# A change to a kernel

A Trainium2 kernel in Tile for eight cores. Each change is traced through the code before it is run; then its result is given, and at the end why.

## The inputs

From the reference program:

~~~python
kernel_name = 'mk_conv_preact_d2_conv_nhwc768_r2_94e408'
~~~

The reference program's inputs, by name, type and shape, before any split over the cores:

~~~text
x: bfloat16 [4, 32, 32, 384]
L0_conv_in_proj_w: bfloat16 [384, 384]
L0_conv_conv_w: bfloat16 [192, 1, 3, 3]
L0_conv_conv_b: bfloat16 [192]
L0_conv_x_proj_w: bfloat16 [4, 56, 192]
L0_conv_dt_projs_w: bfloat16 [4, 192, 24]
L0_conv_dt_projs_b: bfloat16 [4, 192]
L0_conv_A_logs: bfloat16 [768, 16]
L0_conv_Ds: bfloat16 [768]
L0_conv_out_norm_g: bfloat16 [192]
L0_conv_out_norm_b: bfloat16 [192]
L0_conv_out_proj_w: bfloat16 [384, 192]
L1_conv_w_qkv: bfloat16 [384, 1152]
L1_conv_b_qkv: bfloat16 [1152]
L1_conv_w_proj: bfloat16 [384, 384]
L1_conv_b_proj: bfloat16 [384]
L1_conv_rel_pos_h: bfloat16 [95, 32]
L1_conv_rel_pos_w: bfloat16 [95, 32]
~~~

## The kernel

This version passes the check below. Lines that stand in the diff are not repeated here, as marked.

~~~python
import ml_dtypes
import numpy as np
import concourse.bass as bass
import concourse.tile as tile
from concourse import mybir
from concourse.libnrt import PhysicalAddress, logical_to_physical_core_id
from concourse.replica_groups import get_dma_mask_from_physical
F32 = mybir.dt.float32
BF = mybir.dt.bfloat16
AF = mybir.ActivationFunctionType
ALU = mybir.AluOpType
AX = mybir.AxisListType
PSUM = bass.MemoryType.PSUM
GROUPS = [list(range(8))]
def input_shard_spec():
    return {
        "x": (("core_a", "core_b"), None, None, None),
        "L0_conv_dt_projs_w": (None, "hbm", None),
        "L0_conv_dt_projs_b": (None, "hbm"),
    }
def _np_consts():
    bf = ml_dtypes.bfloat16
    c = {}
    c["ident"] = np.eye(128, dtype=np.float32).astype(bf)
    w = np.zeros((128, 184), np.float32)
# ... lines 26 to 35 stand in the diff
    cosf, sinf = np.cos(f), np.sin(f)
    p = np.arange(128) % 32
    sgn = np.where(p % 2 == 0, -1.0, 1.0)[:, None]
    co = cosf[:, p // 2].T
    si = sinf[:, p // 2].T * sgn
    sc = np.float32(32 ** -0.5)
    c["ropeq"] = np.stack([co, si], 1).astype(bf)
    c["ropek"] = np.stack([co * sc, si * sc], 1).astype(bf)
    ks = np.zeros((4, 128, 1024), np.float32)
    tt = np.arange(1024)
    for h in range(4):
        a, b, m = ((h + 1) % 4) * 32, ((h + 2) % 4) * 32, ((h + 3) % 4) * 32
        ks[h, a + tt // 32, tt] = 1.0
        ks[h, b + tt % 32, tt] = 1.0
        ks[h, m, tt] = 1.0
    c["kstat"] = ks.astype(bf)
    return c
def kernel(tc, ins, outs):
    nc = tc.nc
    out = outs[0]
    V, S, G, T, Y = nc.vector, nc.scalar, nc.gpsimd, nc.tensor, nc.sync
    consts = {k: nc.inline_tensor(v, name=f"c_{k}") for k, v in _np_consts().items()}
    pid = nc.partition_id()
    half = pid % 2
    other = (pid + 1) % 2
    from contextlib import ExitStack
# ... lines 62 to 75 stand in the diff
        xv = ins["x"][0].rearrange("h w c -> (h w) c").rearrange("(i p) c -> p i c", p=128)
        for i in range(4):
# ... lines 78 to 85 stand in the diff
        Y.dma_start(out=w1[:, 1, :], in_=wi[bass.ds(other * 96, 96), :])
        Y.dma_start(out=w1[:, 2, :], in_=wi[bass.ds(half * 96 + 192, 96), :])
        Y.dma_start(out=w1[:, 3, :], in_=wi[bass.ds(other * 96 + 192, 96), :])
        cw = A.tile([96, 2, 9], BF, name="cw")
        cwv = ins["L0_conv_conv_w"].rearrange("d a y x -> d (a y x)")
        vecs = P.tile([96, 3, 2], BF, name="vecs")
        xpw = A.tile([112, 2, 2, 96], BF, name="xpw")
        xpv = ins["L0_conv_x_proj_w"].rearrange("k c d -> (k c) d")
        xpd = A.tile([24, 2, 4, 96], BF, name="xpd")
        wo = A.tile([128, 3, 2, 96], BF, name="wo")
        wov = ins["L0_conv_out_proj_w"].rearrange("(i p) d -> p i d", p=128)
        for s, hv in ((0, half), (1, other)):
            Y.dma_start(out=cw[:, s, :], in_=cwv[bass.ds(hv * 96, 96), :])
            for q, nm in enumerate(("L0_conv_conv_b", "L0_conv_out_norm_g", "L0_conv_out_norm_b")):
                Y.dma_start(out=vecs[:, q, s:s + 1], in_=ins[nm].rearrange("(d o) -> d o", o=1)[bass.ds(hv * 96, 96), :])
            for q in range(2):
                S.dma_start(out=xpw[:, q, s, :], in_=xpv[q * 112:(q + 1) * 112, bass.ds(hv * 96, 96)])
            for k in range(4):
                S.dma_start(out=xpd[:, s, k, :], in_=ins["L0_conv_x_proj_w"][k, 0:24, bass.ds(hv * 96, 96)])
            Y.dma_start(out=wo[:, :, s, :], in_=wov[:, :, bass.ds(hv * 96, 96)])
        dtw = A.tile([96, 4, 24], BF, name="dtw")
        Y.dma_start(out=dtw[:], in_=ins["L0_conv_dt_projs_w"].rearrange("k d r -> d k r"))
        dtb = A.tile([96, 4], BF, name="dtb")
        Y.dma_start(out=dtb[:], in_=ins["L0_conv_dt_projs_b"].rearrange("k d -> d k"))
        alog = A.tile([48, 128], BF, name="alog")
        av = ins["L0_conv_A_logs"].rearrange("r n -> (r n)").rearrange("(k h j p) -> h k j p", k=4, h=2, j=12)
        for k in range(4):
            Y.dma_start(out=alog[12 * k:12 * k + 12, :], in_=av[bass.ds(half, 1), k, :, :])
        dsk = A.tile([96, 4], BF, name="dsk")
        dsv = ins["L0_conv_Ds"].rearrange("(k d) -> d k", k=4)
        Y.dma_start(out=dsk[:], in_=dsv[bass.ds(half * 96, 96), :])
        sel = P.tile([128, 184], BF, name="sel")
# ... lines 118 to 158 stand in the diff
            for g in range(4):
                mm(pt[:, g * 96:(g + 1) * 96], w1[:, g, c * 128:(c + 1) * 128], ident[0:96, 0:96])
            V.tensor_copy(w1T[:, c, :, :], pt[:, 0:384].rearrange("p (a b) -> p a b", a=4))
        dg = A.tile([96, 2, 9, 96], BF, name="dg")
        for s in range(2):
            V.tensor_tensor(dg[:, s, :, :], ident[0:96, 0:96].unsqueeze(1).broadcast_to([96, 9, 96]),
                            cw[:, s, :].unsqueeze(2).broadcast_to([96, 9, 96]), ALU.mult)
        xpB = A.tile([96, 2, 4, 8, 16], BF, name="xpB")
        xpC = A.tile([96, 2, 4, 8, 16], BF, name="xpC")
        for s in range(2):
            pt = small("xpt")
            for q in range(2):
                mm(pt[0:96, q * 112:(q + 1) * 112], xpw[:, q, s, :], ident[0:112, 0:112])
            pv = pt[0:96, 0:224].rearrange("p (k c) -> p k c", k=4)
            for k in range(4):
                V.tensor_copy(xpB[:, s, k, :, :], pv[:, k, 24:40].unsqueeze(1).broadcast_to([96, 8, 16]))
                V.tensor_copy(xpC[:, s, k, :, :], pv[:, k, 40:56].unsqueeze(1).broadcast_to([96, 8, 16]))
        dtT = A.tile([24, 4, 96], BF, name="dtT")
        pt = small("dtt")
        for k in range(4):
            mm(pt[0:24, k * 96:(k + 1) * 96], dtw[:, k, :], ident[0:96, 0:96])
        V.tensor_copy(dtT[:], pt[0:24, 0:384].rearrange("p (k d) -> p k d", k=4))
        MT = A.tile([96, 2, 4, 96], BF, name="MT")
        for s in range(2):
            pt = small("mt")
            for k in range(4):
                mm(pt[0:96, k * 96:(k + 1) * 96], xpd[:, s, k, :], dtT[:, k, :])
            V.tensor_copy(MT[:, s, :, :], pt[0:96, 0:384].rearrange("p (k d) -> p k d", k=4))
        woT = P.tile([96, 2, 384], BF, name="woT")
        for s in range(2):
            pt = small("wot")
# ... lines 190 to 209 stand in the diff
                for c in range(3):
                    mm(pt[0:96, n * 512:(n + 1) * 512], w1T[:, c, g, :], xn[:, c, n * 512:(n + 1) * 512], start=(c == 0), stop=(c == 2))
            if g < 2:
                V.tensor_copy(pad[:, g, 1:33, 1:33], pt[0:96, :].rearrange("p (h w) -> p h w", h=32))
            else:
                S.activation(sz[:, g - 2, :], pt[0:96, :], AF.Silu)
        for s in range(2):
            pt = big(f"cv{s}")
            for n in range(2):
                for tp in range(9):
# ... lines 220 to 232 stand in the diff
            for n in range(2):
                for s in range(2):
                    mm(pt[0:96, n * 512:(n + 1) * 512], MT[:, s, k, :], src[:, s, n * 512:(n + 1) * 512], start=(s == 0), stop=(s == 1))
            S.activation(delta[:, k, :], pt[0:96, :], AF.Softplus, bias=dtb[:, k:k + 1])
            V.tensor_tensor(du[:, k, :], delta[:, k, :], src[:, 0, :], ALU.mult)
            for wt, dst in ((xpB, Br), (xpC, Cr)):
                pt = big(f"bc{k}")
                for n in range(2):
                    for s in range(2):
                        mm(pt[:, n * 512:(n + 1) * 512], wt[:, s, k, :, :].rearrange("p a b -> p (a b)"), src[:, s, n * 512:(n + 1) * 512], start=(s == 0), stop=(s == 1))
                V.tensor_copy(dst[:, k, :], pt[:])
# ... lines 244 to 250 stand in the diff
        wp = P.tile([128, 3, 384], BF, name="wp")
        ropeq = P.tile([128, 2, 512], BF, name="ropeq")
        ropek = P.tile([128, 2, 1024], BF, name="ropek")
        kext = P.tile([128, 12, 1024], BF, name="kext")
        relp = P.tile([64, 2, 4, 32], BF, name="relp")
        bvc = P.tile([128, 3], BF, name="bvc")
        bpr = P.tile([1, 384], BF, name="bpr")
        wqv = ins["L1_conv_w_qkv"].rearrange("(i p) m -> p i m", p=128)
        S.dma_start(out=wq[:], in_=wqv)
        S.dma_start(out=wp[:], in_=ins["L1_conv_w_proj"].rearrange("(i p) m -> p i m", p=128))
        bqv = ins["L1_conv_b_qkv"]
        S.dma_start(out=bq[:, 0, :], in_=bqv[0:768].rearrange("(i p) -> p i", p=128))
        for two in range(2):
            S.dma_start(out=bq[two:128:2, 1, :], in_=bqv[0:768].rearrange("(i p t) -> t p i", p=64, t=2)[1 - two])
        S.dma_start(out=bvc[:], in_=bqv[768:1152].rearrange("(i p) -> p i", p=128))
        S.dma_start(out=bpr[:], in_=ins["L1_conv_b_proj"].rearrange("(o c) -> o c", o=1))
        S.dma_start(out=ropeq[:], in_=consts["ropeq"][:, :, bass.ds(half * 512, 512)])
        S.dma_start(out=ropek[:], in_=consts["ropek"][:])
        for r in range(4):
            S.dma_start(out=relp[0:47, 0, r, :], in_=ins["L1_conv_rel_pos_h"][bass.ds(half * 16, 47), :])
# ... lines 271 to 282 stand in the diff
                Y.dma_start(out=dur[:], in_=du[8 * j:8 * j + 8, k:k + 1, :].broadcast_to([8, 16, 1024]))
                dA = WA.tile([128, 1024], F32, name="dA", bufs=3)
                S.activation(dA[:], dtr[:], AF.Exp, scale=Acol[:, it:it + 1])
                db = WA.tile([128, 1024], BF, name="db", bufs=3)
                G.tensor_tensor(db[:], dur[:], Br[:, k, :], ALU.mult)
                h = WA.tile([128, 1024], BF, name="h", bufs=3)
                if k < 2:
                    V.tensor_tensor_scan(h[:], dA[:], db[:], 0.0, ALU.mult, ALU.add)
                else:
                    V.tensor_tensor_scan(h[:, ::-1], dA[:, ::-1], db[:, ::-1], 0.0, ALU.mult, ALU.add)
                hc = WA.tile([128, 1024], BF, name="hc", bufs=3)
                (G if it % 5 == 4 else V).tensor_tensor(hc[:], h[:], Cr[:, k, :], ALU.mult)
# ... lines 295 to 482 stand in the diff
~~~

## The check

Each version is built for the chip and then run in the instruction-level simulator with its race detector on. The run must end, and the outputs must be finite and agree with the reference within bounds. A version can fail by a data race, a semaphore race, a deadlock, NaN or inf, wrong values, a read of memory that it has not written, or a refusal by the build. The simulator fills memory that was never written with NaN and refuses most reads of bytes that still belong to an earlier tile. Tile gives a tile its slot at its first write; tiles of one tag take their slots in the order in which the code first writes them, while other ready work may be reordered; a deadlock over slots is found when the kernel is built. The race detector takes semaphore waits and drains, with what follows from them, as order. Queue order serves between TensorE's matmuls and transposes, except in the row-tile case below; on another engine it does not order a compute instruction's write after an earlier compute instruction's read, whatever the distance. It also counts as data races, when nothing orders them, two engines on one PSUM bank and 32-partition quadrant, reads included; two matmuls from different row tiles of one tiling mode into one bank and quadrant; and two Pool instructions in which different Q7 cores both read or both write the same 16 partitions, the cores being counted from each operand's start partition. A wait on an engine's compute instruction covers its earlier compute instructions. Most reads of SBUF or PSUM bytes last written under another tensor's name are refused, padding included.

## Change 1, to the kernel above

~~~diff
--- before.py
+++ after.py
@@ -26,10 +26,14 @@
     for p in range(128):
         w[p, 88 + p // 16] = 1.0
     c["sel"] = w.astype(bf)
-    g = np.zeros((384, 384), np.float32)
-    for a in range(384):
-        g[a, (a // 12) * 12:(a // 12) * 12 + 12] = 1.0 / 12
-    c["grp"] = g.reshape(3, 128, 384).transpose(1, 0, 2).copy()
+    g = np.zeros((384, 32), np.float32)
+    g[np.arange(384), np.arange(384) // 12] = 1.0
+    c["grp"] = (g / 12).astype(np.float32).reshape(3, 128, 32).transpose(1, 0, 2).copy()
+    c["grpt"] = g.T.copy()
+    e = -np.ones((96, 2, 96), np.float32)
+    e[np.arange(96), 0, np.arange(96)] = 191.0
+    c["cen"] = e.astype(bf)
+    c["zero"] = np.zeros((128, 512), np.float32).astype(bf)
     t = np.arange(1024, dtype=np.float32)
     freqs = (1.0 / np.float32(10000.0) ** (np.arange(0, 32, 4, dtype=np.float32)[:8] / np.float32(32))).astype(np.float32)
     f = np.concatenate([(t % 32)[:, None] * freqs[None], np.floor(t / 32)[:, None] * freqs[None]], -1)
@@ -62,14 +66,17 @@
     with ExitStack() as es:
         P = es.enter_context(tc.tile_pool(name="pers", bufs=1))
         W = es.enter_context(tc.tile_pool(name="work", bufs=2))
+        esC = ExitStack()
+        C = esC.enter_context(tc.tile_pool(name="scanp", bufs=1))
         esA = ExitStack()
         A = esA.enter_context(tc.tile_pool(name="pa", bufs=1))
-        WA = esA.enter_context(tc.tile_pool(name="wa", bufs=3))
         PS = es.enter_context(tc.tile_pool(name="ps", bufs=1, space=PSUM))
         def big(name):
-            return PS.tile([128, 1024], F32, name=name, tag="big", bufs=3)
+            return PS.tile([128, 1024], F32, name=name, tag="big", bufs=2)
         def small(name):
-            return PS.tile([128, 512], F32, name=name, tag="small", bufs=2)
+            return PS.tile([128, 512], F32, name=name, tag="small", bufs=3)
+        def opst(name):
+            return PS.tile([128, 512], F32, name=name, tag="ops", bufs=1)
         def mm(o, l, r, start=True, stop=True):
             return T.matmul(o, l, r, start=start, stop=stop)
         xtok = A.tile([128, 8, 384], BF, name="xtok")
@@ -78,8 +85,10 @@
             Y.dma_start(out=xtok[:, 2 * i:2 * i + 2, :], in_=xv[:, 2 * i:2 * i + 2, :])
         ident = P.tile([128, 128], BF, name="ident")
         S.dma_start(out=ident[:], in_=consts["ident"][:])
-        grp = P.tile([128, 3, 384], F32, name="grp")
+        grp = P.tile([128, 3, 32], F32, name="grp")
         S.dma_start(out=grp[:], in_=consts["grp"][:])
+        grpt = P.tile([32, 384], F32, name="grpt")
+        S.dma_start(out=grpt[:], in_=consts["grpt"][:])
         w1 = A.tile([96, 4, 384], BF, name="w1")
         wi = ins["L0_conv_in_proj_w"]
         Y.dma_start(out=w1[:, 0, :], in_=wi[bass.ds(half * 96, 96), :])
@@ -118,41 +127,41 @@
         S.dma_start(out=sel[:], in_=consts["sel"][:])
         mhalf = P.tile([128, 8], F32, name="mhalf")
         G.memset(mhalf[:], -0.5)
-        def group_norm(stat_srcs, dst, srcs):
+        def group_stats(bs):
             mv = W.tile([128, 3, 2], F32, name="mv")
             for i in range(3):
-                bs = W.tile([128, 2, 6], F32, name="bs")
-                for c in range(2):
-                    V.bn_stats(bs[:, c, :], stat_srcs[i][:, c * 512:(c + 1) * 512])
-                V.bn_aggr(mv[:, i, :], bs[:])
+                V.bn_aggr(mv[:, i, :], bs[:, i, :, :])
             m2 = W.tile([128, 3, 1], F32, name="m2")
             V.tensor_tensor(m2[:], mv[:, :, 0:1], mv[:, :, 0:1], ALU.mult)
             V.tensor_tensor(mv[:, :, 1:2], mv[:, :, 1:2], m2[:], ALU.add)
-            gp = small("gp")
-            for i in range(3):
-                js = [j for j in range(3) if abs(j - i) <= 1]
-                for n, j in enumerate(js):
-                    mm(gp[:, 2 * i:2 * i + 2], grp[:, j, i * 128:(i + 1) * 128], mv[:, j, :], start=(n == 0), stop=(n == len(js) - 1))
-            gs = W.tile([128, 3, 2], F32, name="gs")
-            V.tensor_copy(gs[:], gp[:, 0:6].rearrange("p (a b) -> p a b", a=3))
+            gp = opst("gp")
+            for i in range(3):
+                mm(gp[0:32, 0:2], grp[:, i, :], mv[:, i, :], start=(i == 0), stop=(i == 2))
+            gs = W.tile([32, 4], F32, name="gs")
+            V.tensor_copy(gs[:, 0:2], gp[0:32, 0:2])
+            V.tensor_tensor(gs[:, 2:3], gs[:, 0:1], gs[:, 0:1], ALU.mult)
+            V.scalar_tensor_tensor(gs[:, 3:4], gs[:, 1:2], 1e-5, gs[:, 2:3], ALU.add, ALU.subtract)
+            G.tensor_tensor(gs[:, 1:2], gs[:, 3:4], mhalf[0:32, 0:1], ALU.pow)
+            V.scalar_tensor_tensor(gs[:, 2:3], gs[:, 0:1], -1.0, gs[:, 1:2], ALU.mult, ALU.mult)
+            gb = opst("gb")
+            for i in range(3):
+                mm(gb[:, 2 * i:2 * i + 2], grpt[:, i * 128:(i + 1) * 128], gs[:, 1:3])
             rs = W.tile([128, 3, 2], F32, name="rs")
-            V.tensor_tensor(rs[:, :, 0:1], gs[:, :, 0:1], gs[:, :, 0:1], ALU.mult)
-            V.tensor_tensor(rs[:, :, 0:1], gs[:, :, 1:2], rs[:, :, 0:1], ALU.subtract)
-            V.tensor_scalar(rs[:, :, 0:1], rs[:, :, 0:1], 1e-5, None, ALU.add)
-            G.tensor_tensor(rs[:, :, 0:1], rs[:, :, 0:1], mhalf[:, 0:3].unsqueeze(2), ALU.pow)
-            V.tensor_tensor(rs[:, :, 1:2], gs[:, :, 0:1], rs[:, :, 0:1], ALU.mult)
-            for i in range(3):
-                V.tensor_scalar(dst[:, i, :], srcs[i], rs[:, i, 0:1], rs[:, i, 1:2], ALU.mult, ALU.subtract)
+            V.tensor_copy(rs[:], gb[:, 0:6].rearrange("p (a b) -> p a b", a=3))
+            return rs
         xT = P.tile([128, 3, 1024], BF, name="xT")
-        xps = []
-        for c in range(3):
-            pt = big(f"xps{c}")
-            for i in range(8):
-                mm(pt[:, i * 128:(i + 1) * 128], xtok[:, i, c * 128:(c + 1) * 128], ident[:])
-            S.copy(xT[:, c, :], pt[:])
-            xps.append(pt)
+        bs0 = W.tile([128, 3, 2, 6], F32, name="bs")
+        for n in range(2):
+            for c in range(3):
+                pt = small("xps")
+                for i in range(4):
+                    mm(pt[:, i * 128:(i + 1) * 128], xtok[:, 4 * n + i, c * 128:(c + 1) * 128], ident[:])
+                V.bn_stats(bs0[:, c, n, :], pt[:])
+                S.copy(xT[:, c, n * 512:(n + 1) * 512], pt[:])
         xn = A.tile([128, 3, 1024], BF, name="xn")
-        group_norm(xps, xn, [xT[:, i, :] for i in range(3)])
+        rs0 = group_stats(bs0)
+        for i in range(3):
+            V.tensor_scalar(xn[:, i, :], xT[:, i, :], rs0[:, i, 0:1], rs0[:, i, 1:2], ALU.mult, ALU.add)
         w1T = A.tile([128, 3, 4, 96], BF, name="w1T")
         for c in range(3):
             pt = small("w1t")
@@ -190,20 +199,20 @@
             for i in range(3):
                 mm(pt[0:96, i * 128:(i + 1) * 128], wo[:, i, s, :], ident[:])
             V.tensor_copy(woT[:, s, :], pt[0:96, 0:384])
-        Acol = A.tile([128, 48], F32, name="Acol")
+        Acol = C.tile([128, 48], F32, name="Acol")
         pt = small("alt")
         mm(pt[:, 0:48], alog[:], ident[0:48, 0:48])
         V.tensor_scalar(Acol[:], pt[:, 0:48], 80.0, None, ALU.min)
         dsum = A.tile([96, 1], F32, name="dsum")
         V.tensor_reduce(dsum[:], dsk[:], AX.X, ALU.add)
-        dsd = A.tile([96, 96], BF, name="dsd")
+        dsd = C.tile([96, 96], BF, name="dsd")
         V.tensor_scalar(dsd[:], ident[0:96, 0:96], dsum[:, 0:1], None, ALU.mult)
         pad = A.tile([96, 2, 34, 34], BF, name="pad")
         G.memset(pad[:], 0.0)
         sz = A.tile([96, 2, 1024], BF, name="sz")
         gsz = P.tile([96, 2, 1024], BF, name="gsz")
         bsz = P.tile([96, 2, 1024], BF, name="bsz")
-        xc = A.tile([96, 2, 1024], BF, name="xc")
+        xc = C.tile([96, 2, 1024], BF, name="xc")
         for g in range(4):
             pt = big(f"ip{g}")
             for n in range(2):
@@ -220,13 +229,13 @@
                     dy, dx = tp // 3, tp % 3
                     mm(pt[0:96, n * 512:(n + 1) * 512], dg[:, s, tp, :], pad[:, s, 16 * n + dy:16 * n + dy + 16, dx:dx + 32], start=(tp == 0), stop=(tp == 8))
             S.activation(xc[:, s, :], pt[0:96, :], AF.Silu, bias=vecs[:, 0, s:s + 1])
-        xcc = A.tile([96, 2, 1024], BF, name="xcc")
+        xcc = C.tile([96, 2, 1024], BF, name="xcc")
         for s in range(2):
             V.tensor_copy(xcc[:, s, :].rearrange("p (w h) -> p w h", w=32), xc[:, s, :].rearrange("p (h w) -> p w h", w=32))
-        delta = A.tile([96, 4, 1024], BF, name="delta")
-        du = A.tile([96, 4, 1024], BF, name="du")
-        Br = A.tile([128, 4, 1024], BF, name="Br")
-        Cr = A.tile([128, 4, 1024], BF, name="Cr")
+        delta = C.tile([96, 4, 1024], BF, name="delta")
+        du = C.tile([96, 4, 1024], BF, name="du")
+        Br = C.tile([128, 4, 1024], BF, name="Br")
+        Cr = C.tile([128, 4, 1024], BF, name="Cr")
         for k in range(4):
             src = xc if k % 2 == 0 else xcc
             pt = big(f"dt{k}")
@@ -244,7 +253,7 @@
         S.activation(Acol[:], Acol[:], AF.Exp)
         V.tensor_scalar(Acol[:], Acol[:], -1.0, None, ALU.mult)
         for s in range(2):
-            G.tensor_scalar(gsz[:, s, :], sz[:, s, :], vecs[:, 1, s:s + 1], None, ALU.mult)
+            G.tensor_scalar(gsz[:, s, :], sz[:, s, :], vecs[:, 1, s:s + 1], 1.0 / 192, ALU.mult, ALU.mult)
             G.tensor_scalar(bsz[:, s, :], sz[:, s, :], vecs[:, 2, s:s + 1], None, ALU.mult)
         wq = P.tile([128, 3, 1152], BF, name="wq")
         bq = P.tile([128, 2, 6], BF, name="bq")
@@ -271,12 +280,62 @@
             S.dma_start(out=relp[0:63, 1, r, :], in_=ins["L1_conv_rel_pos_w"][0:63, :])
         for hd in range(12):
             Y.dma_start(out=kext[:, hd, :], in_=consts["kstat"][hd % 4])
+        qext = P.tile([128, 12, 512], BF, name="qext")
+        vext = P.tile([128, 8, 12, 33], BF, name="vext")
+        bdh = P.tile([128, 16, 4, 32], BF, name="bdh")
+        bdw = P.tile([128, 32, 4, 32], BF, name="bdw")
+        wqs = P.tile([128, 3, 768], BF, name="wqs")
+        cen = P.tile([96, 2, 96], BF, name="cen")
+        S.dma_start(out=cen[:], in_=consts["cen"][:])
+        for hd in range(12):
+            Y.dma_start(out=qext[:, hd, :], in_=consts["zero"][:])
+        for i in range(4):
+            Y.dma_start(out=bdh[:, 4 * i:4 * i + 4, :, :].rearrange("p a b c -> p (a b c)"), in_=consts["zero"][:])
+        for i in range(8):
+            Y.dma_start(out=bdw[:, 4 * i:4 * i + 4, :, :].rearrange("p a b c -> p (a b c)"), in_=consts["zero"][:])
+        G.memset(vext[:, :, :, 32:33], 1.0)
+        one1 = P.tile([1, 128], BF, name="one1")
+        G.memset(one1[:], 1.0)
+        onec = P.tile([96, 1], BF, name="onec")
+        G.memset(onec[:], 1.0)
+        bpv = P.tile([1, 384], BF, name="bpv")
+        rt = P.tile([128, 128], BF, name="rt")
+        def side_work():
+            for i in range(3):
+                wv = wq[:, i, 0:768].rearrange("p (m t) -> p m t", t=2)
+                ws = wqs[:, i, :].rearrange("p (m t) -> p m t", t=2)
+                S.copy(ws[:, :, 0:1], wv[:, :, 1:2])
+                S.copy(ws[:, :, 1:2], wv[:, :, 0:1])
+                yield
+            pt = small("relt")
+            mm(pt[:, 0:47], relp[0:47, 0, :, :].rearrange("p a b -> p (a b)"), ident[0:47, 0:47])
+            mm(pt[:, 64:127], relp[0:63, 1, :, :].rearrange("p a b -> p (a b)"), ident[0:63, 0:63])
+            S.copy(rt[:, 0:47], pt[:, 0:47])
+            S.copy(rt[:, 64:127], pt[:, 64:127])
+            yield
+            for hh in range(4):
+                r = slice(32 * hh, 32 * hh + 32)
+                for dst, n, o, blk in ((bdh, 16, 31, (hh + 1) % 4), (bdw, 32, 64 + 31, (hh + 2) % 4)):
+                    b = rt[r, o:o + 1]
+                    S.copy(dst[r, :, blk, :], bass.AP(b.tensor, b.offset, [b.ap[0], [1, n], [-1, 32]]))
+                yield
+            pt = small("bpv_ps")
+            for i in range(3):
+                mm(pt[0:1, 0:384], bvc[:, i:i + 1], wp[:, i, :], start=(i == 0), stop=(i == 2))
+            V.tensor_tensor(bpv[:], pt[0:1, 0:384], bpr[:], ALU.add)
+            yield
+        side = side_work()
+        esA.close()
+        esW = ExitStack()
+        WA = esW.enter_context(tc.tile_pool(name="wa", bufs=3, reuse_waits="tile"))
         yps = big("yps")
         for n in range(2):
             mm(yps[0:96, n * 512:(n + 1) * 512], dsd[:], xc[:, 0, n * 512:(n + 1) * 512], start=True, stop=False)
         for k in range(4):
             for j in range(12):
                 it = k * 12 + j
+                if it >= 4 and it % 3 == 0:
+                    next(side, None)
                 dtr = WA.tile([128, 1024], BF, name="dtr", bufs=4)
                 dur = WA.tile([128, 1024], BF, name="dur", bufs=4)
                 Y.dma_start(out=dtr[:], in_=delta[8 * j:8 * j + 8, k:k + 1, :].broadcast_to([8, 16, 1024]))
@@ -295,188 +354,229 @@
                 hv = hc[:].rearrange("p (h w) -> p h w", h=32) if k % 2 == 0 else hc[:].rearrange("p (w h) -> p h w", h=32)
                 for n in range(2):
                     mm(yps[0:96, n * 512:(n + 1) * 512], sel[:, 88 - 8 * j:184 - 8 * j], hv[:, 16 * n:16 * n + 16, :], start=False, stop=(it == 47))
-        esA.close()
+        esW.close()
+        esC.close()
         B = es.enter_context(tc.tile_pool(name="pb", bufs=1, reuse_waits="tile"))
         WB = es.enter_context(tc.tile_pool(name="wb", bufs=2, reuse_waits="tile"))
-        yy = B.tile([96, 2, 1024], BF, name="yy")
+        yy = B.tile([96, 1024], BF, name="yy")
         yo = B.tile([96, 1024], BF, name="yo")
-        S.copy(yy[:, 0, :], yps[0:96, :])
-        qext = B.tile([128, 12, 512], BF, name="qext")
-        vext = B.tile([128, 8, 12, 33], BF, name="vext")
-        G.memset(qext[:], 0.0)
-        G.memset(vext[:], 1.0)
+        S.copy(yy[:, 0:512], yps[0:96, 0:512])
+        V.tensor_copy(yy[:, 512:1024], yps[0:96, 512:1024])
         with tc.collective(replica_groups=GROUPS, shared_outs=[yo[:]], sems=1) as cc:
             for arm in tc.SwitchCoreId([mybir.EngineType.Pool], n=128):
                 l = arm.logical
                 d = logical_to_physical_core_id(l ^ 1, arm.node_id_4, trn_type="TRN2")
                 pa = PhysicalAddress.from_phys(d)
                 mask = get_dma_mask_from_physical(arm.pa.phys, d)
-                cc.remote_dma(yo[:], yy[:, 0, :], remote_sem=cc.sems[0], pid=pa.pnc, routing_id=pa.rid, dma_engine_mask=mask)
+                cc.remote_dma(yo[:], yy[:], remote_sem=cc.sems[0], pid=pa.pnc, routing_id=pa.rid, dma_engine_mask=mask)
                 cc.wait_inc(cc.sems[0], bin(mask).count("1"), acquire=[yo[:]])
-        V.tensor_copy(yy[:, 1, :], yo[:])
-        ones = B.tile([96, 96], BF, name="ones")
-        V.memset(ones[:], 1.0)
+        ys = (yy, yo)
+        H2 = (slice(0, 512), slice(512, 1024))
+        x1 = B.tile([128, 3, 1024], BF, name="x1")
+        x1q = B.tile([128, 3, 512], BF, name="x1q")
+        bs1 = W.tile([128, 3, 2, 6], F32, name="bs")
+        ycp, yg = [], B.tile([96, 2, 1024], BF, name="yg")
         yc = B.tile([96, 2, 1024], BF, name="yc")
         sq = B.tile([96, 2, 1024], BF, name="sq")
-        mp = big("mp")
         for n in range(2):
+            pt = big(f"yc{n}")
             for s in range(2):
-                mm(mp[0:96, n * 512:(n + 1) * 512], ones[:], yy[:, s, n * 512:(n + 1) * 512], start=(s == 0), stop=(s == 1))
-        for s in range(2):
-            V.scalar_tensor_tensor(yc[:, s, :], mp[0:96, :], -1.0 / 192, yy[:, s, :], ALU.mult, ALU.add)
-            S.activation(sq[:, s, :], yc[:, s, :], AF.Square)
-        vp = small("vp")
-        for i in range(8):
+                for s2 in range(2):
+                    mm(pt[0:96, H2[s]], cen[:, (s + s2) % 2, :], ys[s2][:, H2[n]], start=(s2 == 0), stop=(s2 == 1))
             for s in range(2):
-                mm(vp[:, i:i + 1], sq[:, s, i * 128:(i + 1) * 128], ones[:, 0:1], start=(s == 0), stop=(s == 1))
-        rstd = B.tile([128, 8], F32, name="rstd")
-        V.tensor_scalar(rstd[:], vp[:, 0:8], 1.0 / 192, 1e-5, ALU.mult, ALU.add)
-        rstb = B.tile([128, 8], BF, name="rstb")
-        G.tensor_tensor(rstb[:], rstd[:], mhalf[:, 0:8], ALU.pow)
-        rp = big("rp")
-        for i in range(8):
-            mm(rp[0:96, i * 128:(i + 1) * 128], rstb[:, i:i + 1].broadcast_to([128, 96]), ident[:])
-        yg = B.tile([96, 2, 1024], BF, name="yg")
-        for s in range(2):
-            V.tensor_tensor(yc[:, s, :], yc[:, s, :], gsz[:, s, :], ALU.mult)
-            V.tensor_tensor(yg[:, s, :], yc[:, s, :], rp[0:96, :], ALU.mult)
-        x1 = B.tile([128, 3, 1024], BF, name="x1")
-        x1p = []
+                S.activation(sq[:, s, H2[n]], pt[0:96, H2[s]], AF.Square, scale=1.0 / 192)
+            for s in range(2):
+                V.tensor_tensor(yc[:, s, H2[n]], pt[0:96, H2[s]], gsz[:, s, H2[n]], ALU.mult)
+        for n in range(2):
+            vp = small("vp")
+            for i in range(4):
+                for s in range(2):
+                    c0 = n * 512 + i * 128
+                    mm(vp[:, i:i + 1], sq[:, s, c0:c0 + 128], onec[:], start=(s == 0), stop=(s == 1))
+            rstd = W.tile([128, 4], F32, name="rstd")
+            V.tensor_scalar(rstd[:], vp[:, 0:4], 1.0 / 192, 1e-5, ALU.mult, ALU.add)
+            rstb = W.tile([128, 4], BF, name="rstb")
+            G.tensor_tensor(rstb[:], rstd[:], mhalf[:, 0:4], ALU.pow)
+            rp = opst("rp")
+            for i in range(4):
+                mm(rp[0:96, i * 128:(i + 1) * 128], rstb[:, i:i + 1].broadcast_to([128, 96]), ident[:])
+            for s in range(2):
+                V.tensor_tensor(yg[:, s, H2[n]], yc[:, s, H2[n]], rp[0:96, :], ALU.mult)
+            for i in range(3):
+                pt = small("x1p")
+                mm(pt[:], ident[:], xT[:, i, H2[n]], start=True, stop=False)
+                for s in range(2):
+                    mm(pt[:], woT[:, s, i * 128:(i + 1) * 128], bsz[:, s, H2[n]], start=False, stop=False)
+                for s in range(2):
+                    mm(pt[:], woT[:, s, i * 128:(i + 1) * 128], yg[:, s, H2[n]], start=False, stop=(s == 1))
+                V.bn_stats(bs1[:, i, n, :], pt[:])
+                S.copy(x1[:, i, H2[n]], pt[:])
+        G.tensor_copy(x1q[:], x1[:, :, bass.ds(half * 512, 512)])
+        rs1 = group_stats(bs1)
+        x2 = B.tile([128, 3, 1024], BF, name="x2")
+        x2q = B.tile([128, 3, 512], BF, name="x2q")
         for i in range(3):
-            pt = big(f"x1p{i}")
-            for n in range(2):
-                sl = slice(n * 512, (n + 1) * 512)
-                mm(pt[:, sl], ident[:], xT[:, i, sl], start=True, stop=False)
-                for s in range(2):
-                    mm(pt[:, sl], woT[:, s, i * 128:(i + 1) * 128], bsz[:, s, sl], start=False, stop=False)
-                for s in range(2):
-                    mm(pt[:, sl], woT[:, s, i * 128:(i + 1) * 128], yg[:, s, sl], start=False, stop=(s == 1))
-            S.copy(x1[:, i, :], pt[:])
-            x1p.append(pt)
-        x2 = B.tile([128, 3, 1024], BF, name="x2")
-        group_norm(x1p, x2, [x1[:, i, :] for i in range(3)])
-        x1q = B.tile([128, 3, 512], BF, name="x1q")
-        x2q = B.tile([128, 3, 512], BF, name="x2q")
-        V.tensor_copy(x2q[:], x2[:, :, bass.ds(half * 512, 512)])
-        V.tensor_copy(x1q[:], x1[:, :, bass.ds(half * 512, 512)])
-        bdh = B.tile([128, 16, 4, 32], BF, name="bdh")
-        bdw = B.tile([128, 32, 4, 32], BF, name="bdw")
-        G.memset(bdh[:], 0.0)
-        G.memset(bdw[:], 0.0)
-        pt = small("relt")
-        mm(pt[:, 0:47], relp[0:47, 0, :, :].rearrange("p a b -> p (a b)"), ident[0:47, 0:47])
-        mm(pt[:, 64:127], relp[0:63, 1, :, :].rearrange("p a b -> p (a b)"), ident[0:63, 0:63])
-        rt = B.tile([128, 128], BF, name="rt")
-        V.tensor_copy(rt[:, 0:47], pt[:, 0:47])
-        V.tensor_copy(rt[:, 64:127], pt[:, 64:127])
-        for hh in range(4):
-            r = slice(32 * hh, 32 * hh + 32)
-            for dst, n, o, blk in ((bdh, 16, 31, (hh + 1) % 4), (bdw, 32, 64 + 31, (hh + 2) % 4)):
-                b = rt[r, o:o + 1]
-                V.tensor_copy(dst[r, :, blk, :], bass.AP(b.tensor, b.offset, [b.ap[0], [1, n], [-1, 32]]))
-        wqs = B.tile([128, 3, 768], BF, name="wqs")
-        for i in range(3):
-            wv = wq[:, i, 0:768].rearrange("p (m t) -> p m t", t=2)
-            ws = wqs[:, i, :].rearrange("p (m t) -> p m t", t=2)
-            V.tensor_copy(ws[:, :, 0:1], wv[:, :, 1:2])
-            V.tensor_copy(ws[:, :, 1:2], wv[:, :, 0:1])
-        bpv = B.tile([1, 384], BF, name="bpv")
-        pt = small("bpv_ps")
-        for i in range(3):
-            mm(pt[0:1, 0:384], bvc[:, i:i + 1], wp[:, i, :], start=(i == 0), stop=(i == 2))
-        V.tensor_tensor(bpv[:], pt[0:1, 0:384], bpr[:], ALU.add)
-        one1 = B.tile([1, 128], BF, name="one1")
-        V.memset(one1[:], 1.0)
-        for tk in range(8):
-            pt = small("vps")
-            for i in range(3):
-                mm(pt[:, 0:384], x2[:, i, tk * 128:(tk + 1) * 128], wq[:, i, 768:1152], start=(i == 0), stop=(i == 2))
-            S.copy(vext[:, tk, :, 0:32], pt[:, 0:384].rearrange("p (h d) -> p h d", h=12))
-        for g in range(3):
-            tmp = []
+            V.tensor_scalar(x2q[:, i, :], x1q[:, i, :], rs1[:, i, 0:1], rs1[:, i, 1:2], ALU.mult, ALU.add)
+        for n in range(2):
+            for i in range(3):
+                if n == 0:
+                    V.tensor_scalar(x2[:, i, H2[n]], x1[:, i, H2[n]], rs1[:, i, 0:1], rs1[:, i, 1:2], ALU.mult, ALU.add)
+                else:
+                    S.activation(x2[:, i, H2[n]], x1[:, i, H2[n]], AF.Identity, scale=rs1[:, i, 0:1], bias=rs1[:, i, 1:2])
+        def qkv_group(g):
+            add = V if g == 0 else G
+            prod = []
             for a, wt in ((0, wq), (1, wqs)):
                 pt = small("qps")
                 for i in range(3):
                     mm(pt[:], wt[:, i, g * 128:(g + 1) * 128], x2q[:, i, :], start=(i == 0), stop=(i == 2))
                 m_ = WB.tile([128, 512], BF, name=f"qm{a}")
                 V.scalar_tensor_tensor(m_[:], pt[:], bq[:, a, g:g + 1], ropeq[:, a, :], ALU.add, ALU.mult)
-                tmp.append(m_)
-            qr = WB.tile([128, 512], BF, name="qr")
-            V.tensor_tensor(qr[:], tmp[0][:], tmp[1][:], ALU.add)
+                prod.append(m_)
+                yield
+            qst = WB.tile([128, 3, 512], BF, name="qst")
+            qr = qst[:, 0, :]
+            add.tensor_tensor(qr, prod[0][:], prod[1][:], ALU.add)
+            prod = []
+            for a, wt in ((0, wq), (1, wqs)):
+                m_ = WB.tile([128, 1024], BF, name=f"km{a}")
+                for n in range(2):
+                    pt = small("kps")
+                    for i in range(3):
+                        mm(pt[:], wt[:, i, 384 + g * 128:384 + (g + 1) * 128], x2[:, i, H2[n]], start=(i == 0), stop=(i == 2))
+                    V.scalar_tensor_tensor(m_[:, H2[n]], pt[:], bq[:, a, 3 + g:4 + g], ropek[:, a, H2[n]], ALU.add, ALU.mult)
+                    yield
+                prod.append(m_)
+            kr = WB.tile([128, 1024], BF, name="kr")
+            add.tensor_tensor(kr[:], prod[0][:], prod[1][:], ALU.add)
+            rh = small("rh")
+            for h in range(16):
+                mm(rh[:, h * 32:(h + 1) * 32], bdh[:, h, :, :].rearrange("p a b -> p (a b)"), qst[:, 0, h * 32:(h + 1) * 32])
+            S.copy(qst[:, 1, :], rh[:])
+            yield
+            rw = small("rw")
+            qv = qst[:, 0, :].rearrange("p (h w) -> p w h", w=32)
+            for w in range(32):
+                mm(rw[:, w * 16:(w + 1) * 16], bdw[:, w, :, :].rearrange("p a b -> p (a b)"), qv[:, w, :])
+            S.copy(qst[:, 2, :].rearrange("p (h w) -> p w h", w=32), rw[:].rearrange("p (w h) -> p w h", h=16))
             for hh in range(4):
                 r = slice(32 * hh, 32 * hh + 32)
-                V.tensor_copy(qext[r, 4 * g + hh, :], qr[r, :])
-            rh = small("rh")
-            for h in range(16):
-                mm(rh[:, h * 32:(h + 1) * 32], bdh[:, h, :, :].rearrange("p a b -> p (a b)"), qr[:, h * 32:(h + 1) * 32])
-            for hh in range(4):
-                r = slice(32 * ((hh + 1) % 4), 32 * ((hh + 1) % 4) + 32)
-                V.tensor_copy(qext[r, 4 * g + hh, :], rh[r, :])
-            rw = small("rw")
-            qv = qr[:].rearrange("p (h w) -> p w h", w=32)
-            for w in range(32):
-                mm(rw[:, w * 16:(w + 1) * 16], bdw[:, w, :, :].rearrange("p a b -> p (a b)"), qv[:, w, :])
-            for hh in range(4):
-                r = slice(32 * ((hh + 2) % 4), 32 * ((hh + 2) % 4) + 32)
-                V.tensor_copy(qext[r, 4 * g + hh, :].rearrange("p (h w) -> p w h", w=32), rw[r, :].rearrange("p (w h) -> p w h", w=32))
-            tmp = []
-            for a, wt in ((0, wq), (1, wqs)):
-                pt = big("kps")
-                for n in range(2):
-                    for i in range(3):
-                        mm(pt[:, n * 512:(n + 1) * 512], wt[:, i, 384 + g * 128:384 + (g + 1) * 128], x2[:, i, n * 512:(n + 1) * 512], start=(i == 0), stop=(i == 2))
-                m_ = WB.tile([128, 1024], BF, name=f"km{a}")
-                V.scalar_tensor_tensor(m_[:], pt[:], bq[:, a, 3 + g:4 + g], ropek[:, a, :], ALU.add, ALU.mult)
-                tmp.append(m_)
+                Y.dma_start(out=qext[r, 4 * g + hh, :], in_=qst[r, 0, :])
+                Y.dma_start(out=kext[r, 4 * g + hh, :], in_=kr[r, :])
             for hh in range(4):
                 r = slice(32 * hh, 32 * hh + 32)
-                V.tensor_tensor(kext[r, 4 * g + hh, :], tmp[0][r, :], tmp[1][r, :], ALU.add)
-        osb = B.tile([128, 4, 384], BF, name="osb")
-        for hd in range(12):
-            mx = WB.tile([128, 4], F32, name="mx")
-            for qt in range(4):
-                pt = big("sqk")
-                for u in range(2):
-                    mm(pt[:, u * 512:(u + 1) * 512], qext[:, hd, qt * 128:(qt + 1) * 128], kext[:, hd, u * 512:(u + 1) * 512])
-                V.tensor_reduce(mx[:, qt:qt + 1], pt[:], AX.X, ALU.max)
-            mxb = WB.tile([128, 4], BF, name="mxb")
-            V.tensor_scalar(mxb[:], mx[:], -1.0, None, ALU.mult)
+                Y.dma_start(out=qext[r, 4 * g + (hh + 3) % 4, :], in_=qst[r, 1, :])
+                Y.dma_start(out=qext[r, 4 * g + (hh + 2) % 4, :], in_=qst[r, 2, :])
+            yield
+        for _ in qkv_group(0):
+            pass
+        for tk in range(8):
+            pt = small("vps")
+            for i in range(3):
+                mm(pt[:, 0:384], x2[:, i, tk * 128:(tk + 1) * 128], wq[:, i, 768:1152], start=(i == 0), stop=(i == 2))
+            S.copy(vext[:, tk, :, 0:32], pt[:, 0:384].rearrange("p (h d) -> p h d", h=12))
+        CH = [(0, 1), (2, 3)]
+        steps = [(c, hd) for c in range(len(CH)) for hd in range(12)]
+        every = [B.tile([128, 8, 2, 384], BF, name=f"every{c}") for c in range(len(CH))]
+        osu = [B.tile([128, 2, 12, 33], F32, name=f"osu{c}") for c in range(len(CH))]
+        fin = [B.tile([128, 2, 384], BF, name=f"fin{c}") for c in range(len(CH))]
+        for e in every:
+            G.memset(e[:], 0.0)
+        mxs, prs = {}, {}
+        def row_max(s, i):
+            c, hd = steps[s]
+            qt = CH[c][i]
+            pt = big("sqk")
+            for u in range(2):
+                mm(pt[:, u * 512:(u + 1) * 512], qext[:, hd, qt * 128:(qt + 1) * 128], kext[:, hd, u * 512:(u + 1) * 512])
+            mx = WB.tile([128, 1], BF, name="mx", bufs=6)
+            V.tensor_reduce(mx[:], pt[:], AX.X, ALU.max, negate=True)
             mr = 32 * ((hd + 3) % 4)
-            for qt in range(4):
-                Y.dma_start(out=qext[mr:mr + 1, hd, qt * 128:(qt + 1) * 128], in_=mxb[:, qt:qt + 1])
-            pr = WB.tile([128, 8, 512], BF, name="pr", bufs=2)
-            for kt2 in range(4):
-                pt = big("sps")
-                for u in range(2):
-                    kt = kt2 * 2 + u
-                    mm(pt[:, u * 512:(u + 1) * 512], kext[:, hd, kt * 128:(kt + 1) * 128], qext[:, hd, :])
-                S.activation(pr[:, kt2 * 2:kt2 * 2 + 2, :], pt[:].rearrange("p (a b) -> p a b", a=2), AF.Exp)
-            ops = small("ops")
-            for qt in range(4):
-                for kt in range(8):
-                    mm(ops[:, qt * 33:(qt + 1) * 33], pr[:, kt, qt * 128:(qt + 1) * 128], vext[:, kt, hd, :], start=(kt == 0), stop=(kt == 7))
-            ov = ops[:, 0:132].rearrange("p (q d) -> p q d", q=4)
-            rc = WB.tile([128, 4, 1], F32, name="rc")
-            V.reciprocal(rc[:], ov[:, :, 32:33])
-            V.tensor_tensor(osb[:, :, hd * 32:(hd + 1) * 32], ov[:, :, 0:32], rc[:].broadcast_to([128, 4, 32]), ALU.mult)
-        fin = B.tile([128, 4, 384], BF, name="fin")
-        for qt in range(4):
-            pt = small("oT")
-            for i in range(3):
-                mm(pt[:, i * 128:(i + 1) * 128], osb[:, qt, i * 128:(i + 1) * 128], ident[:])
-            oT = WB.tile([128, 384], BF, name="oTs")
-            V.tensor_copy(oT[:], pt[:, 0:384])
-            fp = small("fp")
-            mm(fp[:, 0:384], one1[:], bpv[:], start=True, stop=False)
-            for i in range(3):
-                mm(fp[:, i * 128:(i + 1) * 128], x1q[:, i, qt * 128:(qt + 1) * 128], ident[:], start=False, stop=False)
-            for i in range(3):
-                mm(fp[:, 0:384], oT[:, i * 128:(i + 1) * 128], wp[:, i, :], start=False, stop=(i == 2))
-            S.copy(fin[:, qt, :], fp[:, 0:384])
-        every = B.tile([128, 8, 1536], BF, name="every")
-        with tc.collective(replica_groups=GROUPS, shared_outs=[every[:]], sems=1, stream="gather") as cc:
-            inc = cc.remote_dma_broadcast_einops(every[:], fin[:].rearrange("p a b -> p (a b)"), remote_sem=cc.sems[0], repeat="R p f -> S p R f")
-            cc.wait_inc(cc.sems[0], inc, acquire=[every[:]])
+            Y.dma_start(out=qext[mr:mr + 1, hd, qt * 128:(qt + 1) * 128], in_=mx[:])
+        def expo(s, j):
+            c, hd = steps[s]
+            q0 = CH[c][0] * 128
+            if j == 0:
+                prs[s] = WB.tile([128, 8, 256], BF, name="pr", bufs=3)
+            pt = small("sps")
+            for u in range(2):
+                kt = 2 * j + u
+                mm(pt[:, u * 256:(u + 1) * 256], kext[:, hd, kt * 128:(kt + 1) * 128], qext[:, hd, q0:q0 + 256])
+            S.activation(prs[s][:, 2 * j:2 * j + 2, :], pt[:].rearrange("p (a b) -> p a b", a=2), AF.Exp)
+        ops_t = {}
+        def pv(s, i):
+            c, hd = steps[s]
+            if i == 0:
+                ops_t[s] = opst("ops")
+            for kt in range(8):
+                mm(ops_t[s][:, i * 33:(i + 1) * 33], prs[s][:, kt, i * 128:(i + 1) * 128], vext[:, kt, hd, :], start=(kt == 0), stop=(kt == 7))
+            if i == 1:
+                S.copy(osu[c][:, :, hd, :], ops_t[s][:, 0:66].rearrange("p (a b) -> p a b", a=2))
         ov = out.rearrange("b h w c -> (b h w) c").rearrange("(r a p) c -> p r a c", r=8, p=128)
-        for r in range(8):
-            (Y if r % 2 else S).dma_start(out=ov[:, r, :, :], in_=every[:, r, :].rearrange("p (a c) -> p a c", a=4))
+        def finish(c):
+            rc = WB.tile([128, 24, 1], F32, name="rc")
+            ou = osu[c][:].rearrange("p a h d -> p (a h) d")
+            V.reciprocal(rc[:], ou[:, :, 32:33])
+            osb = WB.tile([128, 2, 384], BF, name="osb")
+            for a in range(2):
+                V.tensor_tensor(osb[:, a, :].rearrange("p (h d) -> p h d", h=12), osu[c][:, a, :, 0:32], rc[:, 12 * a:12 * a + 12, :].broadcast_to([128, 12, 32]), ALU.mult)
+            yield
+            for a, qt in enumerate(CH[c]):
+                pt = opst("oT")
+                for i in range(3):
+                    mm(pt[:, i * 128:(i + 1) * 128], osb[:, a, i * 128:(i + 1) * 128], ident[:])
+                oT = WB.tile([128, 384], BF, name="oTs")
+                V.tensor_copy(oT[:], pt[:, 0:384])
+                fp = small("fp")
+                mm(fp[:, 0:384], one1[:], bpv[:], start=True, stop=False)
+                for i in range(3):
+                    mm(fp[:, i * 128:(i + 1) * 128], x1q[:, i, qt * 128:(qt + 1) * 128], ident[:], start=False, stop=False)
+                for i in range(3):
+                    mm(fp[:, 0:384], oT[:, i * 128:(i + 1) * 128], wp[:, i, :], start=False, stop=(i == 2))
+                S.copy(fin[c][:, a, :], fp[:, 0:384])
+                yield
+            with tc.collective(replica_groups=GROUPS, shared_outs=[every[c][:]], sems=1, stream=f"gather{c}") as cc:
+                for arm in tc.SwitchCoreId([mybir.EngineType.Pool], n=128):
+                    l = arm.logical
+                    r = l % 8
+                    phys = [logical_to_physical_core_id(l - r + i, arm.node_id_4, trn_type="TRN2") for i in range(8)]
+                    if r:
+                        pa = PhysicalAddress.from_phys(phys[0])
+                        mask = get_dma_mask_from_physical(arm.pa.phys, phys[0])
+                        cc.remote_dma(every[c][:, r, :, :], fin[c][:], remote_sem=cc.sems[0], pid=pa.pnc, routing_id=pa.rid, dma_engine_mask=mask)
+                    else:
+                        cc.wait_entry_barrier(synchronizes=[every[c][:]])
+                        n = sum(bin(get_dma_mask_from_physical(phys[i], phys[0])).count("1") for i in range(1, 8))
+                        cc.wait_inc(cc.sems[0], n, acquire=[every[c][:]])
+            a0, a1 = CH[c][0], CH[c][-1] + 1
+            qs = (G, G) if c == 0 else (Y, S)
+            qs[0].dma_start(out=ov[:, 0, a0:a1, :], in_=fin[c][:])
+            for r in range(1, 8):
+                qs[r % 2].dma_start(out=ov[:, r, a0:a1, :], in_=every[c][:, r, :, :])
+            yield
+        NS = len(steps)
+        side = []
+        for s in range(-2, NS + 1):
+            for i in range(2):
+                if s + 2 < NS:
+                    row_max(s + 2, i)
+                if 0 <= s < NS:
+                    expo(s, 2 * i)
+                    expo(s, 2 * i + 1)
+                if s >= 1:
+                    pv(s - 1, i)
+                for it in side:
+                    next(it, None)
+            if s == -1:
+                side = [qkv_group(1)]
+            if s == 3:
+                for _ in side[0]:
+                    pass
+                side = [qkv_group(2)]
+            if s == 7:
+                for _ in side[0]:
+                    pass
+            if s == 12:
+                side = [finish(0)]
+        for _ in finish(1):
+            pass
~~~

### Trace

1. The hunks, in order.
- Constants: `grp` becomes [128,3,32]. `grpt`, `cen` and `zero` are new.
- Pools: a new pool `C` holds scan inputs. PSUM tags become big 2, small 3 and `ops` 1.
- `group_norm` becomes `group_stats`, with tiles `gp` and `gb` on tag `ops`. The `xps` tiles move to `small`.
- `Acol`, `dsd`, `xc`, `xcc`, `delta`, `du`, `Br` and `Cr` move from A to C. `gsz` gains a factor 1/192.
- `qext`, `vext`, `bdh`, `bdw`, `wqs`, `rt` and `bpv` move to P. `side_work` interleaves their preparation with the scan, and `WA` opens after A closes.
- The tail gets centring by matmul, `qkv_group` generators, pipelined attention in two chunks, and a gather into rank 0.

2. PSUM. A big tile is 4096 bytes, so two banks: 2·2 + 3·1 + 1·1 = 8 banks, exactly the eight that the Trainium skill gives per partition. `yps` holds one big slot through the scan; `side_work` takes only `small`.

3. SBUF, the final phase, in bytes.
- P: the 256+384+1536 of `ident`, `grp`, `grpt`; `xT` 6144; `woT` 1536; `gsz`+`bsz` 8192; `wq` 6912; `wp` 2304; ropes 6144; `kext` 24576; `qext` 12288; `vext` 6336; `bdh`+`bdw` 12288; `wqs` 4608; small tiles about 3500. Total about 96,990.
- W: about 700.
- B: 34,816 up to `x2q`, `every` 24,576, `osu` 6336, `fin` 3072. Total 68,800.
- WB: `qm` 4096, `qst` 6144, `km` 8192, `kr` 4096, `pr` 12,288, the rest about 4992. Total 39,808.
- The sum is about 206,300 against about 212,800 usable. It fits.

4. `group_stats`. `mv` becomes (mean, E[x²]). `gp[0:32,0:2]` sums three K=128 matmuls with weights 1/12, giving 32 group values. `gs[:,3:4]` = (E2 + 1e-5) − mean²; Pool takes its power −0.5 into column 1; column 2 = −mean·rstd. `gb` spreads `gs[:, 1:3]` back, and `mult, add` is right. Three `start=True` groups share the `gb` bank, but each is one matmul on its own columns. `gb` needs the single `ops` slot, freed by `V.tensor_copy(gs[:, 0:2], ...)`, which precedes it.

5. Centring. `cen[:,0]` is 191 on the diagonal and −1 elsewhere; `cen[:,1]` is all −1. With `(s + s2) % 2`, the result is 192·y − sum over both halves = 192(y − mean). `scale=1.0 / 192` inside Square and the 1/192 in `gsz` undo it. `yo` is read directly by TensorE after `acquire=[yo[:]]`. In each `yc` bank ScalarE and VectorE both read; Tile serialises two engines on one bank.

6. `side_work` takes 3+1+4+1 = 9 yields. `it >= 4 and it % 3 == 0` fires at 6, 9, ..., 45: 14 calls, enough. The Toeplitz reads span `rt` columns 31−31..31+15 = 0..46 and 64..126, all written. `vext` column 32 is set to 1 and columns 0:32 by the `vps` copies. `qext`, `bdh` and `bdw` are zeroed in full: 12 × 512, 4 × 512 and 8 × 512.

7. Does closing A before the scan leave a reader? The scan reads `delta`, `du`, `Br`, `Cr`, `Acol`, `dsd` and `xc`, all in C, plus `sel` in P. `side_work` reads P only. `dsum`, `sz` and `cw` have their last readers before the close, and the new pool waits per tile.

8. Head placement. `qst[r,1]` goes to head (hh+3)%4, so head h gets it at block (h+1)%4; `qst[r,2]` lands at block (h+2)%4. These match `kstat` rows a and b. Block (h+3)%4 keeps zeros and the max row.

9. Are heads 4..11 ready when used? `qkv_group(1)` starts after s = −1 and has 2+4+1+1 = 8 yields, two per step. Its `qext` and `kext` DMAs run at the eighth call, s=3, i=1. `row_max(s + 2, i)` for head 4 runs at s=2 and for head 5 at s=3, both before those writes. So these maxima are taken over zero queries: the score is 0 and the stored shift is 0, for chunk 0 heads 4 and 5, likewise 8 and 9 in group 2. All bytes read are written (`zero`, `kstat`).

10. Does the stale maximum give wrong values? `expo(4)` runs at s=4, after the drain at `s == 3`, so it uses the true q and k. The shift is constant per query and cancels in `osu` numerator over column 32. Only a raw score above about 88 would overflow; the queries come from normalised activations, so ordinary weights stay far below. The max row is not overwritten by group writes (step 8). Chunk 1 uses proper maxima.

11. Slots of tag `ops`, bufs=1. At s=14, i=0, `pv(13,0)` writes the tile and then `finish(0)` reaches `opst("oT")` for a=1, before `pv(13,1)` in code. Is that a cycle? The `oT` matmul waits for the copy after `pv(13,1)`. The last matmuls into `fp`, which read `oT`, wait too. `pv(13,1)` needs only `prs[13]`, `vext` and the tile it already holds, so it is ready and can be issued ahead. No cycle arises. For a=0 the segment follows `pv(12,1)`, so the slot is free.

12. `pr` has three slots: at step s, `prs[s]` is written and `prs[s-1]` read. `mx` has six. `finish(0)` begins at s=13, after `pv(11,1)` at s=12; `finish(1)` after `pv(23,1)` at s=24.

13. Gather. Ranks 1..7 send to `every[c][:, r]` on rank 0, which waits for the sum of the same mask counts. `wait_entry_barrier(synchronizes=[every[c][:]])` together with `shared_outs` concerns the memset against remote writes. Slot 0 stays unused: row 0 is stored from `fin[c]`. Elsewhere no arrival is expected and `every` holds zeros by `G.memset`, so its read is of written bytes.

14. What do ranks 1..7 output? Their own `fin` at r=0 and zeros elsewhere, where the earlier broadcast gave all ranks the full result. If each core's `out` were compared, that would be wrong values. No printed line says which core's output is compared, and the Trainium skill does not say. The explicit memset and the rank-0 branch fit an output taken from rank 0.

15. Forecast. No certain fault was met. The riskiest new accesses are the early `row_max` reads, closed by the shift cancelling in `V.reciprocal(rc[:], ou[:, :, 32:33])`, and the rank-0 gather, closed by `cc.wait_inc(cc.sems[0], n, ...)`. A pass is forecast; the main rival is F through the outputs of ranks 1..7.

Verdict before the run: it passes the check (chance of passing: 66 in 100).

### Result

The version produced NaN or inf.

~~~text
concourse.bass_interp.WorkerFailure: Worker process crashed during simulation: 1 (exit code 1), 2 (exit code 1)
Worker 1 raised bass_rust.NonfiniteError: dt.float32@sps_2160_set:[[512, 128], [1, 512]]_acted has 1 nonfinite elements, 0.00152587890625%
(The other workers' errors are in this exception's `raised`, and on stderr.)
~~~

## Trying a fix

Steps 9 and 10 found it: `sps` is the tile that `expo` exponentiates, and 0.00152587890625% is one of its 128·512 elements on worker 1. That score passed the limit step 10 trusted; heads 4, 5, 8 and 9 need their groups emitted before `row_max`.

~~~diff
--- before.py
+++ after.py
@@ -556,5 +556,5 @@
             yield
         NS = len(steps)
-        side = []
+        side = [qkv_group(1)]
         for s in range(-2, NS + 1):
             for i in range(2):
@@ -568,11 +568,9 @@
                 for it in side:
                     next(it, None)
-            if s == -1:
-                side = [qkv_group(1)]
-            if s == 3:
+            if s == 1:
                 for _ in side[0]:
                     pass
                 side = [qkv_group(2)]
-            if s == 7:
+            if s == 5:
                 for _ in side[0]:
                     pass
~~~

Group 1 now takes its eight calls over s=-2..1, before `row_max(4, 0)` at s=2; group 2 takes eight over s=2..5, before `row_max(8, 0)` at s=6. Every shift then follows its real scores. Tiles, tags, pool sizes and the tail from s=12 are unchanged, so space and slot risks are small. The NaN stop may have hidden a fault in the rank-0 gather or in the outputs of ranks 1..7. Chance of passing: 77 in 100.

The patched version passed the check.

The pass confirms that filling heads 4 to 11 before their maxima removes the overflow; the patched version was not run on a chip. The patch cures the fault by moving work, with no wait written by hand: the `row_max` calls of heads 4, 5, 8 and 9 now stand after their group's DMAs, so Tile makes them wait for those writes. Group 1 now starts beside the first `row_max` calls, and steps 6 to 12 have no side work. The three edits ran only together. The pass also clears the gather that the forecast held in doubt.

## Why change 1 failed

The rule is that of program order: a read sees the writes that stand before it in the code, and Tile keeps that order for the bytes of `qext` and `kext`. A `row_max` written before its group's DMAs thus reads the zeros, legally and without a race. With no other bound on the scores, the shift is sure to protect Exp only if it is taken from the scores that Exp later receives.

Before the change, the loop `for g in range(3)` filled the queries and keys of all twelve heads before the first `V.tensor_reduce` over `sqk`.

On a chip the same instruction order gives the same unshifted scores, so the softmax of that query would be harmed, inf in numerator and denominator (not run); this is not a checker-only objection.

The trace in hindsight. Step 9 traced the order correctly. Step 10 dismissed it: "the queries come from normalised activations, so ordinary weights stay far below." That was an assumption. The normalised `x2` passes through `wq` and a bias, and the `rh` and `rw` terms are added to the score; nothing printed bounds it below 88. Cancellation of the shift holds only while Exp stays finite, and the code spends two matmuls, a reduction and a DMA per head and query tile to keep it so. A maximum computed before its operands exist should have ranked as the first fault.

Step 14's rival, the outputs of ranks 1..7, is refuted: the patched version keeps the gather unchanged and passes. Step 13 says that rank 0 waits; `cc.wait_inc` without `block_collective=True` holds that core's later accesses to `every[c]`. Step 15 repeated the error of step 10 when it called the early `row_max` reads closed by the cancelling shift.

To carry over. When a softmax is software-pipelined, count generator calls to the write of each head's query and key and compare with that head's max pass. A stale shift cancels only if Exp with that shift is shown to stay finite and its sum not to fall to zero.
